# A change to a kernel

A Trainium2 kernel in raw Bass. Each change is traced through the code before it is run; then its result is given, and at the end why.

## The inputs

From the reference program:

~~~python
kernel_name = 'mk_adj_ffn_d2_adj_256_98c791'
~~~

The reference program's inputs, by name, type and shape:

~~~text
x: float32 [64, 256, 256]
adj: float32 [64, 256, 256]
nodemask: float32 [64, 256]
L0_gnn_W: float32 [256, 256]
L0_gnn_b: float32 [256]
L0_ffn_sW1: float32 [256, 256]
L0_ffn_sb1: float32 [256]
L0_ffn_sW2: float32 [256, 128]
L0_ffn_sb2: float32 [128]
L0_ffn_sW3: float32 [128, 256]
L0_ffn_sb3: float32 [256]
L0_ffn_eW1: float32 [4, 256, 128]
L0_ffn_eb1: float32 [4, 128]
L0_ffn_eW2: float32 [4, 128, 64]
L0_ffn_eb2: float32 [4, 64]
L0_ffn_eW3: float32 [4, 64, 256]
L0_ffn_eb3: float32 [4, 256]
L0_ffn_gW: float32 [256, 4]
L0_ffn_gb: float32 [4]
L1_gnn_W: float32 [256, 256]
L1_gnn_b: float32 [256]
L1_ffn_router_w: float32 [8, 256]
L1_ffn_w1: float32 [8, 256, 256]
L1_ffn_b1: float32 [8, 256]
L1_ffn_w2: float32 [8, 256, 256]
L1_ffn_b2: float32 [8, 256]
~~~

## The kernel

This version passes the check below. Parts that the changes do not touch are left out, as marked.

~~~python
from contextlib import ExitStack
import numpy as np
import concourse.bass as bass
from concourse import mybir
fp32 = mybir.dt.float32
f32r = mybir.dt.float32r
bf16 = mybir.dt.bfloat16
i32 = mybir.dt.int32
ALU = mybir.AluOpType
ACT = mybir.ActivationFunctionType
AX = mybir.AxisListType
P = 128
GRAPHS, N, D = 64, 256, 256
TOK = GRAPHS * N
T = 4
PT = T * P
PAIRS = GRAPHS // 2
RING = 4
KD = D // P
E0, E1 = 4, 8
EH1, EH2 = 128, 64
# ... lines 22 to 24 left out
CAP = TOK + P
# ... lines 26 to 30 left out
C_ID, C_TRI, C_SEL, C_MH, C_ML = 0, 128, 256, 512, 513
C_REV8, C_REV4, C_CAP, C_TOK, C_J, C_PAD = 514, 522, 526, 526 + R, 530 + R, 530 + R + NJ
C_POW = C_PAD + ROW
C_ALL = C_POW + PACK
# ... lines 35 to 62 left out
BANK, USE, HI_USE, USES, HI_USES = {}, {}, {}, [0] * 8, [0] * 8
for _j, _b in JOBS:
    USES[_b] += 1
    BANK[_j], USE[_j] = _b, USES[_b]
    if _j in SPLIT:
        HI_USES[_b] += 1
        HI_USE[_j] = HI_USES[_b]
W0 = {}
_at = 0
for _n, _c in [("g0", KD * D), ("g1", KD * D), ("sW1", KD * D), ("eW1", E0 * KD * EH1), ("sW2", KD * P), ("eW2", E0 * P),
               ("sW3", D), ("eW3", 2 * D), ("gW", KD * E0)]:
# ... lines 74 to 81 stand in the diff
    bias_parts = nc.dram_tensor("bias_parts", (2, 2 * E1, D), fp32, kind="Internal").ap()
    ctx = ExitStack()
    with ctx:
        def sem(name):
            return ctx.enter_context(nc.semaphore(name))
        def keep(name, shape, dt=fp32, stack=ctx):
            return stack.enter_context(nc.sbuf_tensor(name, shape, dt))
        cst = keep("cst", [P, C_ALL])
        ones_r = keep("ones_r", [P, PT], f32r)
        id_r = keep("id_r", [P, P], f32r)
        sel_r = keep("sel_r", [P, 2 * P], f32r)
        tri_b = keep("tri_b", [P, P], bf16)
# ... lines 94 to 104 stand in the diff
        minus_half = keep("minus_half", [P, 16])
# ... lines 106 to 112 left out
        idx = [keep(f"idx_{s}", [P, 2, T], i32) for s in range(2)]
# ... lines 114 to 120 stand in the diff
        otmp = keep("otmp", [16, D], fp32, stage_stack)
        mb_stage = keep("mb_stage", [2 * E1, D], fp32, stage_stack)
        mb_hi = keep("mb_hi", [2 * E1, D], f32r, stage_stack)
        mb_lo = keep("mb_lo", [2 * E1, D], f32r, stage_stack)
        stage_stack.close()
        A = ExitStack()
        def ka(name, shape, dt=fp32):
            return keep(name, shape, dt, A)
        xnY = ka("xnY", [P, T, D])
        xThY, xTlY = ka("xThY", [P, KD, PT], f32r), ka("xTlY", [P, KD, PT], f32r)
        ThY, TlY = ka("ThY", [P, T, D], f32r), ka("TlY", [P, T, D], f32r)
        xnB = ka("xnB", [P, T, D])
        xThB, xTlB = ka("xThB", [P, KD, PT], f32r), ka("xTlB", [P, KD, PT], f32r)
# ... lines 134 to 140 left out
        xThA, xTlA = ka("xThA", [P, KD, PT], f32r), ka("xTlA", [P, KD, PT], f32r)
# ... lines 142 to 154 left out
        ch = {n: ka("ch_" + n, [P, 2 * T, E1]) for n in ("lg", "key", "ex", "pr", "r1", "oh1", "r2", "oh2", "msk", "w", "c")}
# ... lines 156 to 165 left out
        def kc(name, shape, dt=fp32):
            return keep(name, shape, dt, C)
        WC = 2 * KD * D
# ... lines 169 to 186 left out
        ps = [ctx.enter_context(nc.psum_tensor(f"bank{b}", [P, 512], fp32)) for b in range(8)]
        bank_full = [sem(f"bank_full{b}") for b in range(8)]
        hi_done = [sem(f"hi_done{b}") for b in range(8)]
# ... lines 190 to 196 stand in the diff
        var_ready = {q: sem("var_ready" + q) for q in "0123"}
        rstd_ready = {q: sem("rstd_ready" + q) for q in "0123"}
        xn_ready = {q: sem("xn_ready" + q) for q in "0123"}
        nb_steps = sem("power_steps")
        scale_ready = sem("scale_ready")
        x1_ready, x3_ready = sem("x1_ready"), sem("x3_ready")
        shift_ready, exp_ready, diff_ready, exp2_ready, cb_ready = (sem(s) for s in ("shift_ready", "exp_ready", "diff_ready", "exp2_ready", "cb_ready"))
        gated, gh_ready = sem("gated"), sem("gh_ready")
        mask_ready, idx_ready = sem("mask_ready"), sem("idx_ready")
        choice_steps, dz_ready = sem("choice_steps"), sem("dz_ready")
        pow_ready = {q: sem("pow_ready" + q) for q in "0123"}
        st_ready, mv_ready = {q: sem("st_ready" + q) for q in "0123"}, {q: sem("mv_ready" + q) for q in "0123"}
        scattered = [sem(f"scattered{s}") for s in range(2)]
        last_scattered = [sem(f"last_scattered{r}") for r in range(2)]
        counts_ready, padded, table_ready = sem("counts_ready"), sem("padded"), sem("table_ready")
# ... lines 212 to 220 left out
        dve_setup, act_steps, a_done, b_steps, mb_steps = (sem(n) for n in ("dve_setup", "act_steps", "a_done", "b_steps", "mb_steps"))
        b1_clear = sem("b1_clear")
        mask_turned, mask_loaded, held = sem("mask_turned"), sem("mask_loaded"), sem("held")
        block = ctx.enter_context(nc.Block())
        def val(n, per, k):
            turn, a_turn, first = n
            return first * per + k if a_turn == 0 else turn * (a_turn * per) + (first * per + k)
# ... lines 228 to 232 left out
            return bass.ds(val(n, per, 0), count)
# ... lines 234 to 239 stand in the diff
            eng.sem_inc(held, 1)
# ... lines 241 to 289 left out
        def _(sp):
            sp.dma_start(cst[:, :], a["consts"]).then_inc(misc, 16)
            sp.dma_start(mask_rows[:, :], a["nodemask"]).then_inc(mask_loaded, 16)
# ... lines 293 to 310 stand in the diff
                rows = rows_of(n, PT, PT)
                sp.dma_start(x[slot(n)][:, :, :], a["x"][rows, :].rearrange("(t p) f -> p t f", p=P)).then_inc(x_loaded[slot(n)], 16)
            def load_adj(n):
# ... lines 314 to 327 stand in the diff
                for h in range(4):
                    experts = mstage[:, h * quarter * WC:(h + 1) * quarter * WC].rearrange("p (e w k n) -> p e w k n", e=quarter, w=2, k=KD)
                    for w, name in enumerate(("w1", "w2")):
                        for e in range(quarter):
                            sp.dma_start(experts[:, e, w, :, :], kp(a[name][h * quarter + e])).then_inc(mw_loaded[h], 16)
            def step(k):
# ... lines 334 to 343 left out
                if starts(k):
                    if active(d):
# ... lines 346 to 351 stand in the diff
                for row in loaded(mybir.EngineType.SP, cnt_i, r * E1, E1, E1 * CAP):
                    sp.dma_start(routed[r][bass.ds(row, P), :], fillers).then_inc(padded, 16)
# ... lines 354 to 358 left out
            sp.wait_ge(mb_kept, 2 * 16)
            sp.wait_ge(b1_clear, 1)
            for i, row in enumerate((0, 1)):
                sp.dma_start(b1r[row:row + 1, :].bitcast(fp32), bias_parts[i].rearrange("(a e) n -> a (e n)", a=1)).then_inc(m_loaded, 16)
            sp.wait_ge(padded, (R + E1) * 16)
# ... lines 364 to 378 left out
        def _(act):
            def freed(job, n, ins):
                ins.then_inc(bank_free[BANK[job]], 1)
            def full(job, n):
                act.wait_ge(bank_full[BANK[job]], val(n, USES[BANK[job]], USE[job]))
# ... lines 384 to 389 stand in the diff
                    t = 2 * gph + i
                    ins = nc.scalar.activation(dst[:, t, :], ps[BANK[job]][:, i * D:(i + 1) * D], ACT.Copy, scale=d[:, t:t + 1])
                ins.then_inc(hi_done[BANK[job]], 1)
            def expert_out(i, n):
                job = f"EP{i}"
                full(job, n)
                nc.scalar.activation(ef[:, i, :], ps[BANK[job]][:, :], ACT.Relu, bias=eb2[:, i:i + 1]).then_inc(bank_free[BANK[job]], 1)
            def conv_out(job, n, dst, gph, d):
# ... lines 398 to 401 left out
                ins.then_inc(bank_free[BANK[job]], 1)
            def norm(n, q, src, dst):
                act.wait_ge(rstd_ready[q], val(n, 1, 1))
                for t in range(T):
                    ins = nc.scalar.activation(dst[:, t, 0:D], src[:, t, :], ACT.Identity, scale=rs[q][:, t:t + 1], bias=rs[q][:, 12 + t:13 + t])
                ins.then_inc(xn_ready[q], 1)
            def degrees(n):
                act.wait_ge(adj_loaded[slot(n, 2)], adj_value(n))
# ... lines 410 to 418 stand in the diff
            def router_in(n, i):
                job = f"xT3k{i}"
                full(job, n)
                nc.scalar.activation(xT3[:, i, :], ps[BANK[job]][:, :], ACT.Copy).then_inc(bank_free[BANK[job]], 1)
            def weights_high(h):
                quarter = E1 // 4
                act.wait_ge(mw_loaded[h], 16 * 2 * quarter)
                cols = slice(h * quarter * WC, (h + 1) * quarter * WC)
                nc.scalar.activation(w1h[:, cols], mstage[:, cols], ACT.Copy).then_inc(mw_hi, 1)
            def step(k):
                a, b, c, d, nxt = k, ago(k, 1), ago(k, 2), ago(k, 3), ago(k, -1)
                A, B, C_, D_ = active(a), active(b), active(c), active(d)
                last = k[1] == 0 and k[2] == STEPS - 1
# ... lines 432 to 437 stand in the diff
                    act.wait_ge(scale_ready, val(a, 1, 1))
# ... lines 439 to 445 stand in the diff
                    high_scaled("T0g1", a, ThA, 1, dsc[slot(a)][:, 0, :])
# ... lines 447 to 458 left out
                if B or D_:
                    act.wait_ge(shift_ready, val(b, 1, 1))
                    nc.scalar.activation(ch["ex"][:, :, :], ch["key"][:, :, :], ACT.Exp).then_inc(exp_ready, 1)
                if last:
                    weights_high(2)
# ... lines 464 to 472 stand in the diff
                    high("S2", b, s2h[:, :], ACT.Relu)
                if B or D_:
                    act.wait_ge(diff_ready, val(b, 1, 1))
                    nc.scalar.activation(ch["pr"][:, 0:T, :], ch["w"][:, 0:T, :], ACT.Exp).then_inc(exp2_ready, 1)
# ... lines 477 to 488 left out
                if B:
                    full("CBT", b)
                    nc.scalar.activation(cbT[0:16, :], ps[BANK["CBT"]][0:16, :], ACT.Copy).then_inc(bank_free[BANK["CBT"]], 1)
# ... lines 492 to 494 left out
                if B:
                    expert_out(1, b)
                    for i in range(2):
                        act.wait_ge(gated, val(b, 2, i + 1))
                        nc.scalar.activation(gh[:, i, :], ps[BANK[f"G{i}"]][:, :], ACT.Copy).then_inc(gh_ready, 1)
# ... lines 500 to 505 stand in the diff
                if C_:
                    act.wait_ge(scattered[slot(c, 2)], scatter_value(c))
                    norm(c, "3", x[slot(c)], pay[slot(c, 2)])
            rows = bass.ds(0, PT)
# ... lines 510 to 535 stand in the diff
                act.wait_ge(rows_full, n + 1)
                nc.scalar.activation(gTh[v][:, :], ps[v][:, :], ACT.Copy).then_inc(gT_hi, 1)
            def gelu(t, u, later):
                n, v = unit_of(t, u, later), (u + later) % V2
                act.wait_ge(hid_full, n + 1)
                nc.scalar.activation(hf[v][:, :], ps[2 + v][:, :], ACT.Gelu).then_inc(hf_ready, 1)
            def hidden_high(t, u, later):
                n, v = unit_of(t, u, later), (u + later) % V2
                act.wait_ge(hidT_full, n + 1)
                nc.scalar.activation(hTh[v][:, :], ps[4 + v][:, :], ACT.Copy).then_inc(hT_hi, 1)
            def weighted(t, u, r):
                n, v, q = unit_of(t, u), u % V2, u % U
                act.wait_ge(out_full, n + 1)
                for i in range(UT):
                    half = ps[6 + v][:, i * D:(i + 1) * D]
# ... lines 551 to 571 left out
        def _(dve):
            V = nc.vector
            def low(job, n, dst, hi, op=None):
                dve.wait_ge(hi_done[BANK[job]], val(n, HI_USES[BANK[job]], HI_USE[job]))
                bank = ps[BANK[job]]
                if op is None:
                    ins = V.tensor_tensor(dst, bank[:, :], hi, ALU.subtract)
# ... lines 579 to 584 stand in the diff
                    t = 2 * gph + i
                    ins = V.scalar_tensor_tensor(out=dst[:, t, :], in0=ps[BANK[job]][:, i * D:(i + 1) * D], scalar=d[:, t:t + 1],
                                                 in1=hi[:, t, :].bitcast(fp32), op0=ALU.mult, op1=ALU.subtract)
                ins.then_inc(bank_free[BANK[job]], 1)
# ... lines 589 to 614 left out
            def choices(b, d, B, D_):
                k = [0]
                def after(ins):
                    k[0] += 1
                    ins.then_inc(choice_steps, 1)
# ... lines 620 to 622 left out
                b8 = lambda ap: ap.unsqueeze(2).to_broadcast([P, 2 * T, E1])
                F = slice(None)
                if B:
# ... lines 626 to 632 stand in the diff
                else:
                    V.sem_inc(choice_steps, 1)
                    k[0] += 1
                if D_:
                    job = "RL"
                    dve.wait_ge(bank_full[BANK[job]], val(d, USES[BANK[job]], USE[job]))
                    V.tensor_copy(ch["lg"][:, T:2 * T, :], ps[BANK[job]][:, 0:T * E1].rearrange("p (t e) -> p t e", t=T))\
                        .then_inc(bank_free[BANK[job]], 1)
                    dve.wait_ge(bank_free[BANK[job]], val(d, USES[BANK[job]], USE[job] + 1))
# ... lines 642 to 707 left out
                if D_:
# ... lines 709 to 726 left out
                    V.tensor_tensor(base[:, :], ps[BANK[job]][:, T * R:(T + 1) * R], base[:, :], ALU.add).then_inc(bank_free[BANK[job]], 1)
# ... lines 728 to 735 left out
                else:
# ... lines 737 to 745 stand in the diff
                    low(f"ATg{q}", n, flat(ATl, q), flat(ATh, q).bitcast(fp32))
            def weights_low(h):
                quarter = E1 * WC // 4
                dve.wait_ge(mw_hi, h + 1)
                cols = slice(h * quarter, (h + 1) * quarter)
                V.tensor_tensor(w1l[:, cols], mstage[:, cols], w1h[:, cols].bitcast(fp32), ALU.subtract).then_inc(mw_ready, 1)
            def step(k):
# ... lines 753 to 762 left out
                if A:
# ... lines 764 to 770 stand in the diff
                    low_scaled("T0g1", a, TlA, ThA, 1, dsc[slot(a)][:, 0, :])
                if B:
                    for m in range(2):
                        low(f"S1m{m}", b, hl[:, m, :], hh[:, m, :].bitcast(fp32), ALU.max)
                go()
                go()
# ... lines 777 to 783 stand in the diff
                        low(f"E1e{i}", b, hl[:, 2 + i, :], hh[:, 2 + i, :].bitcast(fp32), ALU.max)
# ... lines 785 to 796 left out
                for i in range(2):
                    if B:
                        low(f"E1e{2 + i}", b, hl[:, i, :], hh[:, i, :].bitcast(fp32), ALU.max)
                    go()
# ... lines 801 to 806 stand in the diff
                if starts(k):
                    scales(nxt)
                if B:
                    for i in range(2):
                        job = f"G{i}"
                        dve.wait_ge(bank_full[BANK[job]], val(b, USES[BANK[job]], USE[job]))
                        dve.wait_ge(bank_free[BANK[f"EP{i}"]], val(b, USES[BANK[f"EP{i}"]], USE[f"EP{i}"] + 1))
                        V.tensor_tensor(ps[BANK[job]][:, :], ps[BANK[job]][:, :], ef[:, i, :], ALU.mult).then_inc(gated, 1)
                    for i in range(2):
                        job = f"G{i}"
                        dve.wait_ge(gh_ready, val(b, 2, i + 1))
                        V.tensor_tensor(gl[:, i, :], ps[BANK[job]][:, :], gh[:, i, :].bitcast(fp32), ALU.subtract).then_inc(bank_free[BANK[job]], 1)
# ... lines 819 to 825 left out
                if B:
                    for q in range(2):
                        job = f"O1g{q}"
                        dve.wait_ge(bank_full[BANK[job]], val(b, USES[BANK[job]], USE[job]))
                        half = x[slot(b)][:, 2 * q:2 * q + 2, :].rearrange("p a b -> p (a b)")
                        V.tensor_tensor(half, half, ps[BANK[job]][:, :], ALU.add).then_inc(bank_free[BANK[job]], 1)
                    for q in range(2):
                        dve.wait_ge(bank_free[BANK[f"O1g{q}"]], val(b, USES[BANK[f"O1g{q}"]], USE[f"O1g{q}"] + 1))
            c0, n = W0["eW2"]
            V.memset(stage[:, c0:c0 + n], 0.0).then_inc(w_ready, 1)
            V.memset(bstage[:, :], 0.0)
            V.memset(ostage[:, :], 0.0).then_inc(w_ready, 1)
            V.memset(minus_half[:, :], -0.5)
            V.memset(ch["lg"][:, :, :], KEY_FLOOR)
            V.memset(ch["pr"][:, :, :], 0.0)
            V.memset(cbT[:, :].bitcast(fp32), 0.0)
# ... lines 842 to 847 stand in the diff
            V.memset(ones_r[:, :].bitcast(fp32), 1.0).then_inc(dve_setup, 1)
            dve.wait_ge(dve_setup, 2)
            dve.wait_ge(misc, 16)
# ... lines 851 to 856 left out
            V.tensor_copy(mask_cols[:, :], ps[0][:, 0:P]).then_inc(dve_setup, 1)
            dve.wait_ge(dve_setup, 3)
            for b in range(8):
                V.sem_inc(bank_free[b], 1)
            first = (None, 0, 0)
            dve.wait_ge(x_loaded[0], 16)
# ... lines 863 to 891 stand in the diff
            def b_step(ins):
# ... lines 893 to 937 left out
            def finish(t, u, r):
# ... lines 939 to 943 left out
                if r == 0:
                    for i in range(UT):
                        ins = V.scalar_tensor_tensor(out=ysb[q][:, i, :], in0=g[q][:, i, 0:D], scalar=g[q][:, i, D + 3:D + 4],
# ... lines 947 to 966 left out
        def _(pool):
# ... lines 968 to 979 left out
            def residual(n, name, add, ready):
                for q in range(2):
                    job = f"{name}g{q}"
                    pool.wait_ge(bank_free[BANK[job]], val(n, USES[BANK[job]], USE[job] + 1))
                    half = lambda b: b[:, 2 * q:2 * q + 2, :].rearrange("p a b -> p (a b)")
# ... lines 985 to 1037 left out
        def _(pe):
            mm, turn = nc.tensor.matmul, nc.tensor.transpose
# ... lines 1040 to 1046 left out
            def mm3(o, left, right, start, stop):
                mm(o, left[0], right[0], start=start, stop=False)
                mm(o, left[0], right[1], start=False, stop=False)
                return mm(o, left[1], right[0], start=False, stop=stop)
            def W(name, lo, cols):
                return w0(0, name, lo, cols), w0(1, name, lo, cols)
            def transposes(n, name, src, blocks=range(KD)):
                for k in blocks:
                    job = f"{name}k{k}"
                    free(job, n)
# ... lines 1057 to 1063 stand in the diff
                    job = f"{name}g{q}"
                    free(job, n)
# ... lines 1066 to 1075 stand in the diff
                    job = f"{name}g{q}"
                    free(job, n)
                    for i in range(2):
                        o = ps[BANK[job]][:, i * D:(i + 1) * D]
                        for jb in range(2):
                            cols = slice(i * P, (i + 1) * P)
# ... lines 1082 to 1087 left out
            def dense(n, job, weights, rights, bias):
                free(job, n)
                o = ps[BANK[job]][:, :]
                if bias is not None:
                    mm(o, brow[:, bias:bias + P], ones_r[:, :], start=True, stop=False)
                for k, (w, x_) in enumerate(zip(weights, rights)):
                    ins = mm3(o, w, x_, bias is None and k == 0, k == len(weights) - 1)
# ... lines 1095 to 1101 stand in the diff
                dense(n, f"EP{i}", [W("eW2", (2 * i + e) * P, P) for e in range(2)], [H[(2 * (i + 1) + e) % 4] for e in range(2)], None)
            H = [(hh[:, m, :], hl[:, m, :]) for m in range(4)]
# ... lines 1104 to 1106 left out
            def lead_adj(n):
                pe.wait_ge(adj_loaded[slot(n, 2)], adj_value(n))
                for q in range(2):
                    job = f"ATg{q}"
                    free(job, n)
                    for jb in range(2):
# ... lines 1113 to 1126 stand in the diff
                if D_:
# ... lines 1128 to 1134 stand in the diff
                    for i in range(KD):
                        read_out(f"xT1k{i}", b)
                    job = "GL"
                    free(job, b)
                    for t in range(T):
                        o = ps[BANK[job]][:, t * 2 * E0:(t + 1) * 2 * E0]
                        for i in range(KD):
                            cols = slice(t * P, (t + 1) * P)
                            mm(o, xThB[:, i, cols], gWp[:, i, :], start=(i == 0), stop=False)
                            ins = mm(o[:, 0:E0], xTlB[:, i, cols], gWp[:, i, 0:E0], start=False, stop=(i == KD - 1))
# ... lines 1145 to 1151 stand in the diff
                    for t in range(T):
                        for i in range(KD):
                            ins = mm(ps[BANK[job]][:, t * E1:(t + 1) * E1], xT3[:, i, t * P:(t + 1) * P], rW[:, i, :], start=(i == 0), stop=(i == KD - 1))
# ... lines 1155 to 1157 left out
                if C_:
                    pe.wait_ge(xn_ready["2"], val(c, 1, 1))
                    transposes(c, "xT2", xnY)
# ... lines 1161 to 1169 stand in the diff
                    experts_in(b, 3)
# ... lines 1171 to 1203 left out
                if B:
                    for i in range(2):
                        if i == 1 and starts(k):
                            lead_adj(nxt)
                        parts = [(q, ps[BANK[f"O1g{q}"]][:, i * D:(i + 1) * D], slice((2 * q + i) * P, (2 * q + i + 1) * P)) for q in range(2)]
# ... lines 1209 to 1213 left out
                        for e in range(2):
                            if i == 0:
                                read_out(f"G{e}", b)
                            for q, o, cols in parts:
                                ins = mm3(o, (gh[:, e, cols], gl[:, e, cols]), W("eW3", e * D, D), False, e == 1)
                                if e == 1 and i == 1:
                                    filled(f"O1g{q}", ins)
# ... lines 1221 to 1227 stand in the diff
                for i in range(UT):
# ... lines 1229 to 1231 left out
                ins.then_inc(full, 1)
# ... lines 1233 to 1238 left out
            def product(bank, w, h, l, experts, full, between=None):
                kept = None
                for i, e in enumerate(experts):
# ... lines 1242 to 1245 left out
                    for k in range(KD):
                        cols = slice((i * KD + k) * P, (i * KD + k + 1) * P)
# ... lines 1248 to 1314 left out
~~~

## The check

Each version is built for the chip and then run in the instruction-level simulator with its race detector on. The run must end, and the outputs must be finite and agree with the reference within bounds. A version can fail by a data race, a semaphore race, a deadlock, NaN or inf, wrong values, a read of memory that it has not written, or a refusal by the build. The simulator fills memory that was never written with NaN and refuses most reads of bytes that still belong to an earlier tile. The race detector takes semaphore waits and drains, with what follows from them, as order. Queue order serves between TensorE's matmuls and transposes, except in the row-tile case below; on another engine it does not order a compute instruction's write after an earlier compute instruction's read, whatever the distance. It also counts as data races, when nothing orders them, two engines on one PSUM bank and 32-partition quadrant, reads included; two matmuls from different row tiles of one tiling mode into one bank and quadrant; and two Pool instructions in which different Q7 cores both read or both write the same 16 partitions, the cores being counted from each operand's start partition. A wait on an engine's compute instruction covers its earlier compute instructions. Most reads of SBUF or PSUM bytes last written under another tensor's name are refused, padding included.

## Change 1, to the kernel above

~~~diff
--- before.py
+++ after.py
@@ -74,8 +74,10 @@
     W0[_n] = (_at, _c)
     _at += _c
 W0_COLS = _at
-B0 = {"g0": 0, "g1": D, "sb1": 2 * D, "eb1": 3 * D, "sb2": 3 * D + E0 * EH1}
-B0_COLS = 3 * D + E0 * EH1 + P
+B0 = {"g0": 0, "g1": D, "sb1": 2 * D, "gb": 3 * D, "eb1": 3 * D + E0, "sb2": 3 * D + E0 + E0 * EH1}
+FOLDED = B0["sb2"]
+B0_COLS = FOLDED + P
+LIFT = 1.0
 LOW_ROW = 32
 def build(nc, a, out):
     routed = [nc.dram_tensor(f"routed{r}", (E1 * CAP + E1 * P, ROW), fp32, kind="Internal").ap() for r in range(2)]
@@ -94,11 +96,10 @@
         ones_b = keep("ones_b", [P, P], bf16)
         w0h = keep("w0h", [P, W0_COLS], f32r)
         w0l = keep("w0l", [P, W0_COLS], f32r)
-        brow = keep("brow", [P, B0_COLS], f32r)
+        brow = keep("brow", [P, P], f32r)
         o_bias = keep("o_bias", [P, D], f32r)
         eb2 = keep("eb2", [P, 2])
         rW = keep("rW", [P, KD, E1])
-        gb = keep("gb", [P, E0])
         gWp = keep("gWp", [P, KD, 2 * E0], f32r)
         base = keep("base", [P, R])
         tok = keep("tok", [P, T])
@@ -114,7 +115,8 @@
         stage_stack = ExitStack()
         stage = keep("stage", [P, W0_COLS], fp32, stage_stack)
         bstage = keep("bstage", [P, B0_COLS], fp32, stage_stack)
-        btmp = keep("btmp", [P, B0_COLS], f32r, stage_stack)
+        btmp = keep("btmp", [P, P], f32r, stage_stack)
+        minus_ones = keep("minus_ones", [P, P], fp32, stage_stack)
         ostage = keep("ostage", [16, D], fp32, stage_stack)
         ohi = keep("ohi", [16, D], f32r, stage_stack)
         olo = keep("olo", [16, D], f32r, stage_stack)
@@ -190,7 +192,9 @@
         bank_free = [sem(f"bank_free{b}") for b in range(8)]
         w_loaded, w_hi, w_ready = sem("w_loaded"), sem("w_hi"), sem("w_ready")
         mb_kept = sem("mb_kept")
-        bias_loaded, o_copied = sem("bias_loaded"), sem("o_copied")
+        bias_loaded, rows_in = sem("bias_loaded"), sem("bias_rows_in")
+        fold_in = [sem(f"fold_in{i}") for i in range(3)]
+        fold_sum, folded = sem("fold_sum"), sem("folded")
         misc = sem("setup_steps")
         x_loaded, adj_loaded = [sem(f"x_loaded{s}") for s in range(RING)], [sem(f"adj_loaded{s}") for s in range(2)]
         deg_ready = sem("deg_ready")
@@ -234,6 +238,24 @@
         def w0(half, name, lo, cols):
             c0, _ = W0[name]
             return (w0h, w0l)[half][:, c0 + lo:c0 + lo + cols]
+        W0_SPLIT = (0, KD * D, W0["sW2"][0] - E0 * KD * EH1, W0["sW2"][0], W0_COLS)
+        part = lambda name: stage[:, W0[name][0]:W0[name][0] + W0[name][1]]
+        by_k = lambda name: part(name).rearrange("p (k n) -> p k n", k=KD)
+        by_expert = part("eW1").rearrange("p (e k n) -> p e k n", e=E0, k=KD)
+        bias_row = lambda name, n: bstage[:, B0[name]:B0[name] + n]
+        def fold_places(i):
+            return ([("g0", ps[4][:, 0:D])], [("g1", ps[5][:, 0:D]), ("sW1", ps[5][:, D:2 * D]), ("gW", ps[7][:, 0:E0])], [("eW1", ps[6][:, :])])[i]
+        BIAS_OF = {"g0": ("g0", D), "g1": ("g1", D), "sW1": ("sb1", D), "gW": ("gb", E0), "eW1": ("eb1", E0 * EH1)}
+        def fold_products(i):
+            for name, o in fold_places(i):
+                yield o, bias_row(*BIAS_OF[name]), [by_expert[:, :, k, :] if name == "eW1" else by_k(name)[:, k, :] for k in range(KD)]
+        def fold_views(i):
+            for name, o in fold_places(i):
+                if name == "eW1":
+                    for k in range(KD):
+                        yield by_expert[:, :, k, :], o.rearrange("p (e n) -> p e n", e=E0)
+                else:
+                    yield by_k(name), o.unsqueeze(1).to_broadcast([P, KD, BIAS_OF[name][1]])
         def b3(ap, n):
             return ap.unsqueeze(2).to_broadcast([P, T, n])
         def hold(eng):
@@ -293,18 +315,18 @@
             col = lambda name: stage[:, W0[name][0]:W0[name][0] + W0[name][1]]
             kp = lambda ap: ap.rearrange("(k p) n -> p k n", p=P)
             k2 = lambda ap, k: ap.rearrange("p (k n) -> p k n", k=k)
-            sp.dma_start(k2(col("g0"), KD), kp(a["g0W"])).then_inc(w_loaded, 16)
-            sp.dma_start(k2(col("g1"), KD), kp(a["g1W"])).then_inc(w_loaded, 16)
-            sp.dma_start(k2(col("sW1"), KD), kp(a["sW1"])).then_inc(w_loaded, 16)
+            sp.dma_start(k2(col("g0"), KD), kp(a["g0W"])).then_inc(fold_in[0], 16)
+            sp.dma_start(k2(col("g1"), KD), kp(a["g1W"])).then_inc(fold_in[1], 16)
+            sp.dma_start(k2(col("sW1"), KD), kp(a["sW1"])).then_inc(fold_in[1], 16)
+            sp.dma_start(k2(col("gW"), KD), kp(a["gW"])).then_inc(fold_in[1], 16)
+            for e in range(E0):
+                sp.dma_start(k2(col("eW1")[:, e * D:(e + 1) * D], KD), kp(a["eW1"][e])).then_inc(fold_in[2], 16)
             sp.dma_start(k2(col("sW2"), KD), kp(a["sW2"])).then_inc(w_loaded, 16)
             sp.dma_start(col("sW3"), a["sW3"]).then_inc(w_loaded, 16)
             sp.dma_start(k2(col("eW3"), 2), a["eW3"].rearrange("(b e) g o -> (e g) b o", b=2)).then_inc(w_loaded, 16)
-            sp.dma_start(k2(col("gW"), KD), kp(a["gW"])).then_inc(w_loaded, 16)
+            sp.wait_ge(w_ready, 1)
             for e in range(E0):
-                sp.dma_start(k2(col("eW1")[:, e * D:(e + 1) * D], KD), kp(a["eW1"][e])).then_inc(w_loaded, 16)
                 c0 = e * P + (e % 2) * EH2
-                if e == 0:
-                    sp.wait_ge(w_ready, 1)
                 sp.dma_start(col("eW2")[:, c0:c0 + EH2], a["eW2"][e]).then_inc(w_loaded, 16)
             sp.dma_start(rW[:, :, :], kp(a["rW"])).then_inc(w_loaded, 16)
             def load(n):
@@ -314,14 +336,15 @@
                 rows = rows_of(n, PT, PT)
                 sp.dma_start(adj[slot(n, 2)][:, :, :], a["adj"][rows, :].rearrange("(t p) f -> p t f", p=P)).then_inc(adj_loaded[slot(n, 2)], 16)
             fillers = cst[:, C_PAD:C_PAD + ROW]
-            sp.wait_ge(w_loaded, 16 * 16)
-            sp.wait_ge(misc, 16)
-            for r in range(2):
-                for e in range(E1):
-                    sp.dma_start(routed[r][E1 * CAP + e * P:E1 * CAP + (e + 1) * P, :], fillers).then_inc(padded, 16)
-            sp.wait_ge(mb_steps, 1)
-            for i, part in enumerate((mb_hi, mb_lo)):
-                sp.dma_start(bias_parts[i], part[:, :].bitcast(fp32)).then_inc(mb_kept, 16)
+            def spare_rows():
+                sp.wait_ge(misc, 16)
+                for r in range(2):
+                    for e in range(E1):
+                        sp.dma_start(routed[r][E1 * CAP + e * P:E1 * CAP + (e + 1) * P, :], fillers).then_inc(padded, 16)
+            def keep_biases():
+                sp.wait_ge(mb_steps, 1)
+                for i, part in enumerate((mb_hi, mb_lo)):
+                    sp.dma_start(bias_parts[i], part[:, :].bitcast(fp32)).then_inc(mb_kept, 16)
             def load_experts():
                 last, quarter = (None, 0, PAIRS - 1), E1 // 4
                 sp.wait_ge(bank_free[BANK["M1g1"]], val(last, USES[BANK["M1g1"]], USE["M1g1"] + 1))
@@ -346,6 +369,10 @@
                         sp.wait_ge(xn_ready["3"], val(d, 1, 1))
                         hold(sp)
                     load(nxt)
+                if k[1] == 0 and k[2] == 0:
+                    keep_biases()
+                if k[1] == 0 and k[2] == 1:
+                    spare_rows()
             over_steps(sp, step)
             sp.wait_ge(counts_ready, 1)
             def fill_up(r):
@@ -384,6 +411,9 @@
             def high(job, n, dst, func=ACT.Copy):
                 full(job, n)
                 nc.scalar.activation(dst, ps[BANK[job]][:, :], func).then_inc(hi_done[BANK[job]], 1)
+            def high_lifted(job, n, dst):
+                full(job, n)
+                nc.scalar.activation(dst, ps[BANK[job]][:, :], ACT.Copy, bias=LIFT).then_inc(hi_done[BANK[job]], 1)
             def high_scaled(job, n, dst, gph, d):
                 full(job, n)
                 for i in range(2):
@@ -410,9 +440,16 @@
                 for t in range(T):
                     ins = nc.scalar.activation(junk[:, t, :], adj[slot(n, 2)][:, t, :], ACT.Copy, accum_out=deg[:, t:t + 1])
                 ins.then_inc(deg_ready, 1)
+            def split_high(i):
+                lo, hi = W0_SPLIT[i:i + 2]
+                if i < 3:
+                    act.wait_ge(folded, i + 1)
+                else:
+                    act.wait_ge(w_loaded, 8 * 16)
+                nc.scalar.activation(w0h[:, lo:hi], stage[:, lo:hi], ACT.Copy).then_inc(w_hi, 1)
             def lead_rows(n):
                 for i in range(KD):
-                    high(f"xT0k{i}", n, xThA[:, i, :])
+                    high_lifted(f"xT0k{i}", n, xThA[:, i, :])
             def lead_adj(n):
                 for q in range(2):
                     high(f"ATg{q}", n, ATh[slot(n)][:, q, :, :].rearrange("p a b -> p (a b)"))
@@ -432,6 +469,7 @@
                 if k[1] == 0 and k[2] == 0:
                     act.wait_ge(x_loaded[0], 16)
                     norm(a, "0", x[0], xnA)
+                    split_high(0)
                     lead_rows(a)
                     lead_adj(a)
                 if A:
@@ -439,7 +477,7 @@
                     high_scaled("T0g0", a, ThA, 0, dsc[slot(a)][:, 0, :])
                 if B:
                     for i in range(KD):
-                        high(f"xT1k{i}", b, xThB[:, i, :])
+                        high_lifted(f"xT1k{i}", b, xThB[:, i, :])
                 if D_:
                     router_in(d, 0)
                 if A:
@@ -464,9 +502,12 @@
                 if A:
                     for q in range(2):
                         conv_out(f"M0g{q}", a, xnA, q, dsc[slot(a)][:, 0, :])
+                    if k[1] == 0 and k[2] == 0:
+                        for i in range(1, 4):
+                            split_high(i)
                 if C_:
                     for i in range(KD):
-                        high(f"xT2k{i}", c, xThY[:, i, :])
+                        high_lifted(f"xT2k{i}", c, xThY[:, i, :])
                 if B:
                     for i in range(2):
                         high(f"E1e{i}", b, hh[:, 2 + i, :], ACT.Relu)
@@ -500,6 +541,9 @@
                 if starts(k):
                     lead_rows(nxt)
                 if A:
+                    if k[1] == 0 and k[2] == 0:
+                        act.wait_ge(w_ready, 7)
+                        act.wait_ge(mb_kept, 2 * 16)
                     norm(a, "1", x[slot(a)], xnB)
                 if starts(k):
                     lead_adj(nxt)
@@ -510,26 +554,21 @@
             act.dma_start(adj[0][:, :, :], a["adj"][rows, :].rearrange("(t p) f -> p t f", p=P)).then_inc(adj_loaded[0], 16)
             act.dma_start(x[0][:, :, :], a["x"][rows, :].rearrange("(t p) f -> p t f", p=P)).then_inc(x_loaded[0], 16)
             act.wait_ge(w_ready, 2)
+            row_of = lambda src: (src if len(src.shape) == 1 else src.rearrange("e n -> (e n)")).rearrange("(a n) -> a n", a=1)
+            for name, src in (("g0", a["g0b"]), ("g1", a["g1b"]), ("sb1", a["sb1"]), ("gb", a["gb"]), ("eb1", a["eb1"])):
+                flat = row_of(src)
+                act.dma_start(bstage[0:1, B0[name]:B0[name] + flat.shape[1]], flat).then_inc(rows_in, 16)
             for row in (0, LOW_ROW):
-                for name, src in (("g0", a["g0b"]), ("g1", a["g1b"]), ("sb1", a["sb1"]), ("eb1", a["eb1"]), ("sb2", a["sb2"])):
-                    flat = src if len(src.shape) == 1 else src.rearrange("e n -> (e n)")
-                    n = flat.shape[0]
-                    act.dma_start(bstage[row:row + 1, B0[name]:B0[name] + n], flat.rearrange("(a n) -> a n", a=1)).then_inc(bias_loaded, 16)
+                act.dma_start(bstage[row:row + 1, FOLDED:FOLDED + P], row_of(a["sb2"])).then_inc(bias_loaded, 16)
             for r0 in (0, 4, 8):
                 act.dma_start(ostage[r0:r0 + 4, :], a["eb3"]).then_inc(bias_loaded, 16)
             for r0 in (12, 13):
                 act.dma_start(ostage[r0:r0 + 1, :], a["sb3"].rearrange("(a n) -> a n", a=1)).then_inc(bias_loaded, 16)
             for b in range(2):
                 act.dma_start(eb2[:, b:b + 1], a["eb2"].rearrange("e (g a) -> (e g) a", a=1)[b * P:(b + 1) * P, :]).then_inc(bias_loaded, 16)
-            act.dma_start(gb[:, :], a["gb"].rearrange("(a n) -> a n", a=1).to_broadcast([P, E0])).then_inc(bias_loaded, 16)
             for w, name in enumerate(("b1", "b2")):
                 act.dma_start(mb_stage[w * E1:(w + 1) * E1, :], a[name]).then_inc(bias_loaded, 16)
             degrees((None, 0, 0))
-            act.wait_ge(w_loaded, 16 * 16)
-            for i in range(4):
-                cols = slice(i * W0_COLS // 4, (i + 1) * W0_COLS // 4)
-                nc.scalar.activation(w0h[:, cols], stage[:, cols], ACT.Copy).then_inc(w_hi, 1)
-            act.wait_ge(mb_kept, 2 * 16)
             over_steps(act, step)
             def rows_high(t, u, later):
                 n, v = unit_of(t, u, later), (u + later) % V2
@@ -579,6 +618,10 @@
                 else:
                     ins = V.scalar_tensor_tensor(out=dst, in0=bank[:, :], scalar=0.0, in1=hi, op0=op, op1=ALU.subtract)
                 ins.then_inc(bank_free[BANK[job]], 1)
+            def low_lifted(job, n, dst, hi):
+                dve.wait_ge(hi_done[BANK[job]], val(n, HI_USES[BANK[job]], HI_USE[job]))
+                V.scalar_tensor_tensor(out=dst, in0=ps[BANK[job]][:, :], scalar=LIFT, in1=hi, op0=ALU.add, op1=ALU.subtract)\
+                    .then_inc(bank_free[BANK[job]], 1)
             def low_scaled(job, n, dst, hi, gph, d):
                 dve.wait_ge(hi_done[BANK[job]], val(n, HI_USES[BANK[job]], HI_USE[job]))
                 for i in range(2):
@@ -626,7 +669,7 @@
                     job = "GL"
                     dve.wait_ge(bank_full[BANK[job]], val(b, USES[BANK[job]], USE[job]))
                     gates = ps[BANK[job]][:, 0:T * 2 * E0].rearrange("p (t e) -> p t e", t=T)
-                    after(V.tensor_tensor(ch["lg"][:, 0:T, 0:E0], gates[:, :, 0:E0], gb[:, :].unsqueeze(1).to_broadcast([P, T, E0]), ALU.add))
+                    after(V.tensor_copy(ch["lg"][:, 0:T, 0:E0], gates[:, :, 0:E0]))
                     settle()
                     V.tensor_tensor(ch["lg"][:, 0:T, 0:E0], ch["lg"][:, 0:T, 0:E0], gates[:, :, E0:2 * E0], ALU.add).then_inc(bank_free[BANK[job]], 1)
                     dve.wait_ge(bank_free[BANK[job]], val(b, USES[BANK[job]], USE[job] + 1))
@@ -737,9 +780,41 @@
                     V.sem_inc(choice_steps, 14)
                     k[0] += 14
                 assert k[0] == CHOICE_STEPS, k[0]
+            def fold(i):
+                dve.wait_ge(fold_sum, i + 1)
+                for ins in [V.scalar_tensor_tensor(out=w, in0=sums, scalar=1.0 / (LIFT * D), in1=w, op0=ALU.mult, op1=ALU.add)
+                            for w, sums in fold_views(i)]:
+                    pass
+                ins.then_inc(folded, 1)
+            def split_low(i):
+                lo, hi = W0_SPLIT[i:i + 2]
+                dve.wait_ge(w_hi, i + 1)
+                V.tensor_tensor(w0l[:, lo:hi], stage[:, lo:hi], w0h[:, lo:hi].bitcast(fp32), ALU.subtract).then_inc(w_ready, 1)
+            def other_biases():
+                dve.wait_ge(bias_loaded, 16 * 9)
+                V.tensor_copy(brow[:, :], bstage[:, FOLDED:FOLDED + P]).then_inc(dve_setup, 1)
+                V.tensor_copy(ohi[:, :], ostage[:, :])
+                V.tensor_copy(mb_hi[:, :], mb_stage[:, :]).then_inc(dve_setup, 1)
+                dve.wait_ge(dve_setup, 5)
+                V.tensor_tensor(mb_lo[:, :], mb_stage[:, :], mb_hi[:, :].bitcast(fp32), ALU.subtract).then_inc(mb_steps, 1)
+                V.tensor_copy(btmp[LOW_ROW:LOW_ROW + 1, :], brow[LOW_ROW:LOW_ROW + 1, :].bitcast(fp32)).then_inc(dve_setup, 1)
+                V.tensor_tensor(olo[:, :], ostage[:, :], ohi[:, :].bitcast(fp32), ALU.subtract).then_inc(dve_setup, 1)
+                dve.wait_ge(dve_setup, 7)
+                V.tensor_tensor(brow[LOW_ROW:LOW_ROW + 1, :], bstage[LOW_ROW:LOW_ROW + 1, FOLDED:FOLDED + P], btmp[LOW_ROW:LOW_ROW + 1, :].bitcast(fp32),
+                                ALU.subtract)
+                V.tensor_scalar(otmp[:, :], ohi[:, :].bitcast(fp32), cst[0:16, C_MH:C_MH + 1], None, ALU.mult)
+                V.memset(o_bias[:, :].bitcast(fp32), 0.0).then_inc(dve_setup, 1)
+                dve.wait_ge(dve_setup, 8)
+                V.scalar_tensor_tensor(out=o_bias[0:16, :], in0=olo[:, :].bitcast(fp32), scalar=cst[0:16, C_ML:C_ML + 1], in1=otmp[:, :],
+                                       op0=ALU.mult, op1=ALU.add)
+            def gate_weights():
+                dve.wait_ge(w_ready, 6)
+                for half in range(2):
+                    ins = V.tensor_copy(gWp[:, :, half * E0:(half + 1) * E0], w0(half, "gW", 0, KD * E0).bitcast(fp32).rearrange("p (k e) -> p k e", k=KD))
+                ins.then_inc(w_ready, 1)
             def lead_rows(n):
                 for i in range(KD):
-                    low(f"xT0k{i}", n, xTlA[:, i, :], xThA[:, i, :].bitcast(fp32))
+                    low_lifted(f"xT0k{i}", n, xTlA[:, i, :], xThA[:, i, :].bitcast(fp32))
             def lead_adj(n):
                 flat = lambda t, q: t[slot(n)][:, q, :, :].rearrange("p a b -> p (a b)")
                 for q in range(2):
@@ -764,7 +839,7 @@
                     low_scaled("T0g0", a, TlA, ThA, 0, dsc[slot(a)][:, 0, :])
                 if B:
                     for i in range(KD):
-                        low(f"xT1k{i}", b, xTlB[:, i, :], xThB[:, i, :].bitcast(fp32))
+                        low_lifted(f"xT1k{i}", b, xTlB[:, i, :], xThB[:, i, :].bitcast(fp32))
                 if C_:
                     stats(c, "2", x[slot(c)])
                 if A:
@@ -777,7 +852,7 @@
                 go()
                 for i in range(KD):
                     if C_:
-                        low(f"xT2k{i}", c, xTlY[:, i, :], xThY[:, i, :].bitcast(fp32))
+                        low_lifted(f"xT2k{i}", c, xTlY[:, i, :], xThY[:, i, :].bitcast(fp32))
                     go()
                 for i in range(2):
                     if B:
@@ -801,6 +876,13 @@
                 go()
                 for _ in chain:
                     pass
+                if k[1] == 0 and k[2] == 0:
+                    for i in range(1, 3):
+                        fold(i)
+                    other_biases()
+                    for i in range(1, 4):
+                        split_low(i)
+                    gate_weights()
                 if A:
                     dve.wait_ge(x1_ready, val(a, 2, 2))
                     stats(a, "1", x[slot(a)])
@@ -842,6 +924,7 @@
             V.memset(ones_b[:, :], 1.0)
             V.memset(cb[:, :, :].bitcast(fp32), 0.0)
             V.memset(btmp[:, :].bitcast(fp32), 0.0)
+            V.memset(minus_ones[:, :], -1.0)
             V.memset(otmp[:, :], 1.0).then_inc(dve_setup, 1)
             dve.wait_ge(dve_setup, 1)
             V.memset(cb[:, :, 12:14].bitcast(fp32), 1.0)
@@ -863,29 +946,8 @@
             stats(first, "0", x[0])
             degree_factors(first)
             scales(first)
-            dve.wait_ge(bias_loaded, 16 * 20)
-            V.tensor_copy(brow[:, :], bstage[:, :]).then_inc(dve_setup, 1)
-            V.tensor_copy(ohi[:, :], ostage[:, :])
-            V.tensor_copy(mb_hi[:, :], mb_stage[:, :]).then_inc(dve_setup, 1)
-            dve.wait_ge(dve_setup, 5)
-            V.tensor_tensor(mb_lo[:, :], mb_stage[:, :], mb_hi[:, :].bitcast(fp32), ALU.subtract).then_inc(mb_steps, 1)
-            V.tensor_copy(btmp[LOW_ROW:LOW_ROW + 1, :], brow[LOW_ROW:LOW_ROW + 1, :].bitcast(fp32)).then_inc(dve_setup, 1)
-            V.tensor_tensor(olo[:, :], ostage[:, :], ohi[:, :].bitcast(fp32), ALU.subtract).then_inc(dve_setup, 1)
-            dve.wait_ge(dve_setup, 7)
-            V.tensor_tensor(brow[LOW_ROW:LOW_ROW + 1, :], bstage[LOW_ROW:LOW_ROW + 1, :], btmp[LOW_ROW:LOW_ROW + 1, :].bitcast(fp32), ALU.subtract)
-            V.tensor_scalar(otmp[:, :], ohi[:, :].bitcast(fp32), cst[0:16, C_MH:C_MH + 1], None, ALU.mult)
-            V.memset(o_bias[:, :].bitcast(fp32), 0.0).then_inc(dve_setup, 1)
-            dve.wait_ge(dve_setup, 8)
-            V.scalar_tensor_tensor(out=o_bias[0:16, :], in0=olo[:, :].bitcast(fp32), scalar=cst[0:16, C_ML:C_ML + 1], in1=otmp[:, :],
-                                   op0=ALU.mult, op1=ALU.add)
-            for i in range(4):
-                dve.wait_ge(w_hi, i + 1)
-                cols = slice(i * W0_COLS // 4, (i + 1) * W0_COLS // 4)
-                V.tensor_tensor(w0l[:, cols], stage[:, cols], w0h[:, cols].bitcast(fp32), ALU.subtract).then_inc(w_ready, 1)
-            dve.wait_ge(w_ready, 6)
-            for half in range(2):
-                ins = V.tensor_copy(gWp[:, :, half * E0:(half + 1) * E0], w0(half, "gW", 0, KD * E0).bitcast(fp32).rearrange("p (k e) -> p k e", k=KD))
-            ins.then_inc(w_ready, 1)
+            fold(0)
+            split_low(0)
             over_steps(dve, step)
             dve.wait_ge(idx_ready, PAIRS)
             k = [0]
@@ -1057,7 +1119,7 @@
                     for t in range(T):
                         ins = turn(ps[BANK[job]][:, t * P:(t + 1) * P], src[:, t, k * P:(k + 1) * P], ident)
                     filled(job, ins)
-            def linear(n, name, xt, h, l, w, bias, graphs=range(2)):
+            def linear(n, name, xt, h, l, w, graphs=range(2)):
                 if 0 in graphs:
                     read_out(f"{xt}k1", n)
                 for q in graphs:
@@ -1066,10 +1128,9 @@
                     for i in range(2):
                         t = 2 * q + i
                         o = ps[BANK[job]][:, i * D:(i + 1) * D]
-                        mm(o, ones_r[:, 0:P], brow[:, B0[bias]:B0[bias] + D], start=True, stop=False)
                         for k in range(KD):
                             cols = slice(t * P, (t + 1) * P)
-                            ins = mm3(o, (h[:, k, cols], l[:, k, cols]), W(w, k * D, D), False, k == KD - 1)
+                            ins = mm3(o, (h[:, k, cols], l[:, k, cols]), W(w, k * D, D), k == 0, k == KD - 1)
                     filled(job, ins)
             def conv(n, s, name, h, l, loops, graphs=range(2)):
                 for q in graphs:
@@ -1095,7 +1156,7 @@
                 filled(job, ins)
             def experts_in(n, i):
                 e_blocks = [W("eW1", i * D + k * EH1, EH1) for k in range(KD)]
-                dense(n, f"E1e{i}", e_blocks, [(xThB[:, k, :], xTlB[:, k, :]) for k in range(KD)], B0["eb1"] + i * EH1)
+                dense(n, f"E1e{i}", e_blocks, [(xThB[:, k, :], xTlB[:, k, :]) for k in range(KD)], None)
             def experts_mid(n, i):
                 for e in range(2):
                     read_out(f"E1e{2 * i + e}", n)
@@ -1113,14 +1174,25 @@
                         for i in range(2):
                             ins = turn(ps[BANK[job]][:, jb * N + i * P:jb * N + (i + 1) * P], adj[slot(n, 2)][:, 2 * q + i, jb * P:(jb + 1) * P], ident)
                     filled(job, ins)
+            def column_sums(i):
+                pe.wait_ge(fold_in[i], 16 * (1, 3, 4)[i])
+                sums = fold_products(i)
+                for o, bias, parts in sums:
+                    mm(o, ones_r[:, 0:P].bitcast(fp32), bias, start=True, stop=False)
+                    for k, part in enumerate(parts):
+                        ins = mm(o, minus_ones[:, :], part, start=False, stop=k == KD - 1)
+                ins.then_inc(fold_sum, 1)
             def step(k):
                 a, b, c, d, nxt = k, ago(k, 1), ago(k, 2), ago(k, 3), ago(k, -1)
                 A, B, C_, D_ = active(a), active(b), active(c), active(d)
                 if k[1] == 0 and k[2] == 0:
                     lead_rows(a)
                     lead_adj(a)
+                    pe.wait_ge(w_ready, 3)
+                if k[1] == 0 and k[2] == 1:
+                    pe.wait_ge(w_ready, 7)
                 if A:
-                    linear(a, "T0", "xT0", xThA, xTlA, "g0", "g0", (0,))
+                    linear(a, "T0", "xT0", xThA, xTlA, "g0", (0,))
                 if B:
                     pe.wait_ge(xn_ready["1"], val(b, 1, 1))
                     transposes(b, "xT1", xnB)
@@ -1128,7 +1200,10 @@
                     pe.wait_ge(xn_ready["3"], val(d, 1, 1))
                     transposes(d, "xT3", pay[slot(d, 2)], (0,))
                 if A:
-                    linear(a, "T0", "xT0", xThA, xTlA, "g0", "g0", (1,))
+                    linear(a, "T0", "xT0", xThA, xTlA, "g0", (1,))
+                if k[1] == 0 and k[2] == 0:
+                    column_sums(1)
+                    column_sums(2)
                 if D_:
                     transposes(d, "xT3", pay[slot(d, 2)], (1,))
                 if B:
@@ -1145,7 +1220,7 @@
                     filled(job, ins)
                     xT = [(xThB[:, i, :], xTlB[:, i, :]) for i in range(KD)]
                     for m in range(2):
-                        dense(b, f"S1m{m}", [W("sW1", i * D + m * P, P) for i in range(KD)], xT, B0["sb1"] + m * P)
+                        dense(b, f"S1m{m}", [W("sW1", i * D + m * P, P) for i in range(KD)], xT, None)
                 if D_:
                     job = "RL"
                     free(job, d)
@@ -1161,9 +1236,9 @@
                 if B:
                     experts_in(b, 0)
                     experts_in(b, 1)
-                    dense(b, "S2", [W("sW2", i * P, P) for i in range(KD)], H[0:2], B0["sb2"])
+                    dense(b, "S2", [W("sW2", i * P, P) for i in range(KD)], H[0:2], 0)
                 if C_:
-                    linear(c, "T1", "xT2", xThY, xTlY, "g1", "g1")
+                    linear(c, "T1", "xT2", xThY, xTlY, "g1")
                 if B:
                     experts_in(b, 2)
                     experts_mid(b, 0)
@@ -1221,7 +1296,9 @@
             pe.wait_ge(misc, 16)
             pe.wait_ge(mask_loaded, 16)
             turn(ps[0][:, 0:P], mask_rows[:, :], ident).then_inc(mask_turned, 1)
-            pe.wait_ge(w_ready, 7)
+            pe.wait_ge(rows_in, 5 * 16)
+            pe.wait_ge(dve_setup, 2)
+            column_sums(0)
             over_steps(pe, step)
             pe.wait_ge(table_ready, 1)
             def turned(bank, src, full):
~~~

### Trace

1. Hunks in order.
- `B0` gains `gb`; `FOLDED` and `LIFT` are added.
- `brow` and `btmp` shrink to [P, P], `gb` goes, and `minus_ones` arrives in the stage stack.
- `rows_in`, `fold_in[3]`, `fold_sum` and `folded` are added, `o_copied` goes, and the fold helpers name banks 4 to 7.
- SP: weight loads are spread over `fold_in[0..2]` and `w_loaded`; `spare_rows` and `keep_biases` move into steps 1 and 0.
- ACT: `high_lifted`, `split_high`, new waits in step 0, and bias DMAs regrouped over `rows_in` and `bias_loaded`.
- DVE: `low_lifted`, `fold`, `split_low`, `other_biases`, `gate_weights`; the setup block moves into step 0.
- PE: `linear` loses its bias matmul, three dense calls pass another bias, and `column_sums` and new `w_ready` waits appear.

2. Arithmetic. `column_sums` forms bias minus the column sum of W, broadcast to all partitions. `fold` adds that divided by 256 to every row of W. With x lifted by 1, the product is xW + colsum + (b - colsum) + (sum of x)·c, where c is the folded row. The normalised x has zero row sum, so this gives xW + b. `high_lifted` and `low_lifted` split bank + 1 consistently. S2 keeps a bias at offset 0 of `brow`, which now holds only `sb2`. This closes.

3. Weight ranges. g0, g1 and sW1 take 512 columns each, eW1 1024, sW2 256, eW2 512, sW3 256, eW3 512, gW 8, for 4104 in all. `W0_SPLIT` is (0, 512, 1536, 2560, 4104). Split 0 waits `folded` 1, split 1 waits 2, split 2 waits 3. Split 3 waits `w_loaded` 8*16 and follows the earlier waits, so gW is folded too. Each column range is covered once.

4. Load counts. `fold_in[0]` gets 1 DMA, `fold_in[1]` gets g1, sW1 and gW, and `fold_in[2]` gets four experts; PE waits 16, 48 and 64. `w_loaded` gets sW2, sW3, eW3, four eW2 pieces and rW, which is 8, and ACT waits 128. `rows_in` gets five rows and PE waits 80. All are full counts.

5. `bias_loaded` counts. DVE has `dve.wait_ge(bias_loaded, 16 * 9)` in `other_biases`. The printed increments are: two `sb2` rows (0 and `LOW_ROW`), three `eb3` copies at rows 0, 4, 8, two `sb3` rows, two `eb2` columns, and two `mb_stage` halves. That is 2 + 3 + 2 + 2 + 2 = 11 DMAs, or 176. The old code gave 10 + 3 + 2 + 2 + 1 + 2 = 20 and waited 16 * 20, so the method agrees with the passing constant. The new wait is 144, two DMAs short.

6. Does another edge order the last two? ACT issues all eleven from one queue. The Trainium skill's page on DMA says completion is not FIFO per issuing engine, and that an intermediate semaphore value does not tell which bytes have landed. So any nine completions, or partial increments of all eleven, can make 144. `rows_in` counts other DMAs issued earlier. `misc`, `fold_sum`, `w_hi` and `folded` carry nothing from these eleven. No ACT wait on `bias_loaded` is printed. Afterwards DVE reads `bstage[:, FOLDED:...]`, `ostage` and `mb_stage`, any of which may still be in flight. The wait can be met by different increments, and the reads behind it are left unordered with the writes.

7. `w_ready` counts. Two setup memsets make 2, `split_low(0)` 3, splits 1 to 3 make 6, `gate_weights` 7. PE waits 3 before T0 and 7 before step 1; ACT waits 7 before `norm` "1". These agree. `dve_setup` reaches 3 after the mask, then 5, 7 and 8 in `other_biases`, as its waits need.

8. First-step cycle? PE `column_sums(0)` raises `fold_sum` to 1, DVE raises `folded` to 1, ACT runs `split_high(0)`, and DVE `split_low(0)` gives `w_ready` 3. ACT's norm before that needs statistics which DVE issued before `fold(0)`. No cycle shows. Whether the later chain needs an ACT degree pass placed behind `split_high(1)` lies in left-out lines.

9. Overlay. Stage space is 16416 + 5648 + 512 + 512 + 4096 + 3072 = 30256 bytes. The A stack's xnY through xTlB take 8 × 4096 = 32768, so xnA and ThA lie beyond it. In step 0 the printed overlaid write is xnB, bytes 20480 to 24576, guarded by `w_ready` 7 and `mb_kept` 32. `w_ready` 7 follows DVE's last stage reads and, through `fold_sum` 3, PE's reads of `bstage` and `minus_ones`. This closes for xnB as far as those reads go; the DMA writes into `bstage` and `ostage` under it hang on the count of step 5.

10. First writers. `minus_ones` is set before `dve_setup` 1, and `ones_r` gives 2, which PE awaits. `bstage` zeros precede `w_ready` 2, on which ACT's row DMAs wait. The fp32 matmuls read SBUF and write at most 512 fp32 columns of one bank. Sums in banks 4 to 7 bypass `bank_free`; T0 waits for fold 0, but the job-to-bank map is left out, so that point stays open.

11. Weighing. The one definite defect is the count of step 5: 144 awaited on a semaphore that eleven unordered DMAs raise to 176. It is present on every schedule, even if the data happen to have landed. It appears both as an ambiguous wait and as an unordered read of `mb_stage` or `ostage`. The wait is executed before the reads, and its ambiguity is exactly a semaphore race, so that is the likelier first report, with the data race close behind.

Verdict before the run: it fails with a semaphore race (chance of passing: 4 in 100).

### Result

The version failed with a semaphore race.

~~~text
SemaphoreRace: DVE (I-4686) waits for semaphore $128 bias_loaded >= 144, which can be met by Activation (I-2511) (incremented it to 16), Activation (I-2512) (incremented it to 32), Activation (I-2513) (incremented it to 48), Activation (I-2514) (incremented it to 64), Activation (I-2515) (incremented it to 80), Activation (I-2516) (incremented it to 96), Activation (I-2517) (incremented it to 112), Activation (I-2518) (incremented it to 128), Activation (I-2519) (incremented it to 144) and also by Activation (I-2513) (incremented it to 48), Activation (I-2514) (incremented it to 64), Activation (I-2515) (incremented it to 80), Activation (I-2516) (incremented it to 96), Activation (I-2517) (incremented it to 112), Activation (I-2518) (incremented it to 128), Activation (I-2519) (incremented it to 144), Activation (I-2520) (incremented it to 160), Activation (I-2521) (incremented it to 17
~~~

## Trying a fix

Steps 5 and 6 of the trace found this fault. The message's `bias_loaded >= 144` is `dve.wait_ge(bias_loaded, 16 * 9)` in `other_biases`; I-2511 to I-2521, where the text is cut, are the eleven ACT DMAs. The wait has to ask for all of them, 176.

~~~diff
--- before.py
+++ after.py
@@ -792,5 +792,5 @@
                 V.tensor_tensor(w0l[:, lo:hi], stage[:, lo:hi], w0h[:, lo:hi].bitcast(fp32), ALU.subtract).then_inc(w_ready, 1)
             def other_biases():
-                dve.wait_ge(bias_loaded, 16 * 9)
+                dve.wait_ge(bias_loaded, 16 * 11)
                 V.tensor_copy(brow[:, :], bstage[:, FOLDED:FOLDED + P]).then_inc(dve_setup, 1)
                 V.tensor_copy(ohi[:, :], ostage[:, :])
~~~

Eleven DMAs of 16 make 176, so only the full set can meet the wait, and the reads of `bstage`, `ostage` and `mb_stage` come after every landing. All eleven are issued before `over_steps` on ACT and wait on nothing later, so no deadlock arises. The counts of `w_loaded`, `rows_in`, `fold_in` and `w_ready` agree. The remaining risk is the use of banks 4 to 7 by the sums, where the job map is left out. Chance of passing: 90 in 100.

The patched version passed the check.

The run confirms that waiting for all eleven transfers removes the fault in the simulator; the patched version was not run on a chip. The patch cures the fault and adds no order beyond what the reads need. It gives up no part of the change, and no other printed wait needs mending. The forecast's doubt about banks 4 to 7, tied to the left-out job map, did not show in this run.

## Why change 1 failed

The rule that decides the case is the check's own, as its message words it: a wait that different sets of increments can meet is refused. The Trainium skill's DMA page gives the ground for it. Before the change, `dve.wait_ge(bias_loaded, 16 * 20)` asked for every transfer on the semaphore, so one full count protected all the reads behind it. On a chip the short wait could let in stale or partly landed biases; how often was not measured.

The trace in hindsight. The forecast before the run was right, in its verdict and in the kind of failure. Steps 5 and 6 decided it, and both hold.

Two doubts rested on left-out lines: a first-step cycle in step 8, and in step 10 the sums in banks 4 to 7 beside the job-to-bank map. The patched version keeps both arrangements and passed the check, which settles them for the simulator only. The trace named a data race as the other face of the same short count; none was reported for the patched version.

To carry over. When a change adds, drops or regroups DMAs on one completion semaphore, expand every loop that raises it and compare the sum of the increments, 16 times that count where each adds 16, with each wait. A smaller value leaves open which transfers have landed, unless each transfer that it does not count is ordered after the wait or after the increments that the wait counts. Here the eleven DMAs were issued with no such order between them.
